# A change to a kernel

A Trainium2 kernel in raw Bass. Each change is traced through the code before it is run; then its result is given, and at the end why.

## The inputs

From the reference program:

~~~python
kernel_name = 'mk_adj_resnorm_d2_adj_r2_35a902'
_drawn_inputs = setup_inputs
def setup_inputs(seed: int=0):
    np.random.seed(seed)
    _w = jnp.asarray
    def _rec_inputs():
        import jax
        import jax.numpy as jnp
        _gk = jax.random.key(seed)
        x = 7.22e-05 + 1 * jax.random.normal(jax.random.fold_in(_gk, 1), (4096, 256), jnp.float32)
        _w = (1.0 + jnp.arange(4096, dtype=jnp.float32)) ** (-0.5)
        _w = _w / _w.mean()
        _pij = jnp.clip(0.00390625 * _w[:, None] * _w[None, :], 0.0, 1.0)
        _a = jax.random.uniform(jax.random.fold_in(_gk, 2), (4096, 4096)) < _pij
        _a = jnp.logical_or(_a, jnp.eye(4096, dtype=bool))
        _af = _a.astype(jnp.float32)
        _af = _af * jax.random.uniform(jax.random.fold_in(_gk, 3), (4096, 4096), jnp.float32, 0.05, 1)
        adj = _af
        return (x, adj)
    x, adj = _rec_inputs()
    def _L0_gnn_setup():
        import jax, jax.numpy as jnp
        import numpy as np
        N = 8192
        F_IN = 256
        F_OUT = 256
        key = jax.random.key(seed)
        k = jax.random.split(key, 6)
        h = jax.random.normal(k[0], (N, F_IN), dtype=jnp.float32)
        adj = jax.random.uniform(k[1], (N, N), dtype=jnp.float32)
        W_neigh = jax.random.normal(k[2], (F_OUT, F_IN), dtype=jnp.float32) * (1.0 / np.sqrt(F_IN))
        b_neigh = jax.random.normal(k[3], (F_OUT,), dtype=jnp.float32) * 0.01
        W_self = jax.random.normal(k[4], (F_OUT, F_IN), dtype=jnp.float32) * (1.0 / np.sqrt(F_IN))
        b_self = jax.random.normal(k[5], (F_OUT,), dtype=jnp.float32) * 0.01
        return {'h': h, 'adj': adj, 'W_neigh': W_neigh, 'b_neigh': b_neigh, 'W_self': W_self, 'b_self': b_self}
    _L0_gnn_all = _L0_gnn_setup()
    _L0_gnn_in = {k: v for k, v in _L0_gnn_all.items() if k in ('W_neigh', 'b_neigh', 'W_self', 'b_self')}
    del _L0_gnn_all
    def _L1_gnn_setup():
        import jax, jax.numpy as jnp
        import numpy as np
        N = 4096
        DIN = 256
        DOUT = 256
        key = jax.random.key(seed)
        k1, k2, k3 = jax.random.split(key, 3)
        x = jax.random.normal(k1, (N, DIN), dtype=jnp.float32)
        adj = jax.random.uniform(k2, (N, N), dtype=jnp.float32)
        W = jax.random.normal(k3, (DIN, DOUT), dtype=jnp.float32) * (1.0 / np.sqrt(DIN))
        b = jnp.zeros((DOUT,), dtype=jnp.float32)
        return {'x': x, 'adj': adj, 'W': W, 'b': b}
    _L1_gnn_all = _L1_gnn_setup()
    _L1_gnn_in = {k: v for k, v in _L1_gnn_all.items() if k in ('W', 'b')}
    del _L1_gnn_all
    return {'x': x, 'adj': adj, 'L0_gnn_W_neigh': _L0_gnn_in['W_neigh'], 'L0_gnn_b_neigh': _L0_gnn_in['b_neigh'], 'L0_gnn_W_self': _L0_gnn_in['W_self'], 'L0_gnn_b_self': _L0_gnn_in['b_self'], 'L1_gnn_W': _L1_gnn_in['W'], 'L1_gnn_b': _L1_gnn_in['b']}
def setup_inputs(seed=0):
    import zlib
    import numpy as np
    out = dict(_drawn_inputs(seed))
    spreads = {'L1_gnn_b': (0.0, 0.1)}
    factors = {'L0_gnn_b_neigh': 8.0, 'L0_gnn_b_self': 8.0}
    for name, (base, spread) in spreads.items():
        noise = np.random.default_rng([zlib.crc32(name.encode()), seed]).standard_normal(out[name].shape)
        drawn = base * np.exp(spread * noise) if base else spread * noise
        out[name] = jnp.asarray(drawn.astype(out[name].dtype))
    for name, factor in factors.items():
        out[name] = (out[name] * factor).astype(out[name].dtype)
    return out
~~~

## The kernel

This version passes the check below. Parts that the changes do not touch are left out, as marked.

~~~python
import numpy as np
import concourse.bass as bass
from concourse import mybir
from contextlib import ExitStack
N = 4096
F = 256
P = 128
FH = F // P
JT = N // P
IB = 512
NB = N // IB
TB = IB // P
UJ = 2
NU = JT // UJ
UW = UJ * IB
RING = 4
XC = 4
WHOLE = XC // UJ
ZOWN = JT - TB
HB = IB // 2
HT = TB // 2
TAIL = NU - RING
WARM = 10
SU = (1, 5, 7, 9, 11, 12, 13)
NS = len(SU)
SRING = 3
T_AT = XC + FH
T_UNITS = (4, 6, 9, 11)
S_AT = T_AT + 2 * NS
QP = 32
QS = IB // QP
EPS_DEG = 1e-5
EPS_NORM = 1e-5
TINY = 1e-35
def build(nc, x_nat, xt_in, adj_in, wn_in, bn_in, ws_in, bs_in, w1_in, b1_in, out):
    f32 = mybir.dt.float32
    f32r = mybir.dt.float32r
    bf16 = mybir.dt.bfloat16
    ALU = mybir.AluOpType
    ACT = mybir.ActivationFunctionType
    AX = mybir.AxisListType
    ctx = ExitStack()
    with ctx:
        def sb(name, shape, dt=f32):
            return ctx.enter_context(nc.sbuf_tensor(name, shape, dt))
        def sem(name):
            return ctx.enter_context(nc.semaphore(name))
        x1_dram = nc.dram_tensor("x1_scratch", [NB, TB, P, F], f32, kind="Internal").ap()
        xs = sb("xs", [P, JT, 2, F], f32r)
        zs = sb("zs", [P, ZOWN, 2, F], f32r)
        raw = sb("raw", [P, RING, UW])
        hi = sb("hi", [P, RING, UW], f32r)
        lo = sb("lo", [P, RING, UW], f32r)
        acc = sb("acc", [P, 2, UW])
        st_hi = sb("st_hi", [P, FH, IB], f32r)
        st_lo = sb("st_lo", [P, FH, IB], f32r)
        xt = sb("xt_sb", [P, FH, IB])
        wn = sb("wn_sb", [P, 2, FH, F], f32r)
        ws = sb("ws_sb", [P, 2, FH, F], f32r)
        w1_hi, w1_lo = xs[:, TB:TB + FH, 0, :], xs[:, TB:TB + FH, 1, :]
        res = sb("res", [P, TB, F])
        tt = sb("tt", [P, TB, F])
        bias0 = sb("bias0", [P, F])
        bias1 = sb("bias1", [P, F])
        unit_mat = sb("unit_mat", [P, P + 3 * QP], bf16)
        block_sums = sb("block_sums", [P, 2 * QS])
        sum_parts = sb("sum_parts", [P, 3, QS], bf16)
        row_sums = sb("row_sums", [P, TB])
        ones = sb("ones", [P, 1])
        marks = sb("marks", [P, 3])
        root_in = sb("root_in", [P, 2 * TB])
        root = sb("root", [P, 2 * TB])
        inv_root = sb("inv_root", [P, 2 * TB])
        newton = sb("newton", [P, 2 * TB])
        rstd = inv_root[:, 0:TB]
        pos = sb("pos", [P, TB])
        rdeg = sb("rdeg", [P, TB])
        d_all = sb("d_all", [P, JT])
        d_cur = sb("d_cur", [P, TB])
        stats = sb("stats", [P, TB, 6])
        mv = sb("mv", [P, TB, 2])
        sums = sb("sums", [P, TB])
        nmean = sb("nmean", [P, TB])
        squares = sb("squares", [P, TB])
        nmr = sb("nmr", [P, TB])
        eps = sb("eps", [P, 1])
        ps_main = [ctx.enter_context(nc.psum_tensor(f"ps_main{i}", [P, FH, IB], f32)) for i in range(2)]
        ps_epi = ctx.enter_context(nc.psum_tensor("ps_epi", [P, TB, 2 * F], f32))
        raw_full = [sem(f"raw_full{s}") for s in range(RING)]
        x_first_full = sem("x_first_full")
        warm_set = sem("warm_set")
        part_ready, late_ready = sem("part_ready"), sem("late_ready")
        x_full = [sem(f"x_full{s}") for s in range(2)]
        wn_full, ws_full, w1_full, bias_full = sem("wn_full"), sem("ws_full"), sem("w1_full"), sem("bias_full")
        xt_full, res_full = sem("xt_full"), sem("res_full")
        z_joined, t_chain, t_ready = sem("z_joined"), sem("t_chain"), sem("t_ready")
        th_ready, tl_ready = sem("th_ready"), sem("tl_ready")
        s_chain, s_ready = sem("s_chain"), sem("s_ready")
        sh_ready, sl_ready = sem("sh_ready"), sem("sl_ready")
        own_ready = sem("own_ready")
        own_zeroed, u_chain, c_ready = sem("own_zeroed"), sem("u_chain"), sem("c_ready")
        tt_stored = sem("tt_stored")
        ones_set = sem("ones_set")
        xh_ready, xl_ready = sem("xh_ready"), sem("xl_ready")
        wh_ready, wl_ready = sem("wh_ready"), sem("wl_ready")
        xth_ready, xtl_ready = sem("xth_ready"), sem("xtl_ready")
        h_ready, l_ready, acc_done = sem("h_ready"), sem("l_ready"), sem("acc_done")
        bias_summed, unit_set, parts_ready = sem("bias_summed"), sem("unit_set"), sem("parts_ready")
        unit_done = sem("unit_done")
        sth_ready, stl_ready = sem("sth_ready"), sem("stl_ready")
        rs_summed, rs_copied = sem("rs_summed"), sem("rs_copied")
        tile_done, tile_read = sem("tile_done"), sem("tile_read")
        root_ready, root_taken = sem("root_ready"), sem("root_taken")
        mean_ready, squares_ready = sem("mean_ready"), sem("squares_ready")
        norm_ready = sem("norm_ready")
        spread_ready, last_rstd = sem("spread_ready"), sem("last_rstd")
        x1_ready, zh_ready, z_ready = sem("x1_ready"), sem("zh_ready"), sem("z_ready")
        half_done, y_ready = sem("half_done"), sem("y_ready")
        dve_chain = sem("dve_chain")
        block = ctx.enter_context(nc.Block())
        def slot(u):
            return u % RING
        def is_last(e):
            return isinstance(e, int) and e == NB - 1
        def is_first(b):
            return isinstance(b, int) and b == 0
        def xt_unit(b):
            return 11 if is_first(b) else 9
        def x_stage(c):
            if c == 0:
                return acc[:, 1, :].rearrange("p (t f) -> p t f", t=XC)
            return (res, tt)[c % 2][:, :, :]
        def w_stage(i):
            return acc[:, 1, i * IB:(i + 1) * IB].rearrange("p (k f) -> p k f", k=FH)
        def wait_x_split(eng, c):
            eng.wait_ge(xl_ready, c + 1)
        def z_tile(t, e):
            if is_last(e):
                return xs[:, t:t + 1]
            return zs[:, bass.ds(e * TB + t, 1)]
        def late_columns(f):
            return ps_main[0][:, f, 0:HB]
        late_rows = xt[:, FH - 1, HB:IB]
        w1_raw = xt[:, FH - 1, 0:F]
        def by_seven(layer, b):
            return layer == 1 and not isinstance(b, int)
        def tile_sums(layer, e, parity, t):
            if layer == 0 or isinstance(e, int) or t < HT:
                own = 0 if layer == 0 or isinstance(e, int) else parity * HT
                return ps_epi[:, own + t, :]
            return ps_main[parity][:, t - HT, :]
        def own_sums(parity, i):
            return ps_epi[:, parity * HT + i // 2, i % 2 * HB:(i % 2 + 1) * HB]
        own_sbuf = xt
        def s_index(b, u):
            return b * NS + (SU.index(u) - NS)
        def s_sums_of(parity, u):
            return acc[:, (SU.index(u) + 1 - parity) % 2, :]
        def s_sum(parity, u, i):
            return s_sums_of(parity, u)[:, i * HB:(i + 1) * HB]
        def s_part(part, u):
            at = S_AT + SU.index(u) % SRING * 4 + part * 2
            return xs[:, at:at + 2].rearrange("p a c f -> p (a c f)")
        def t_part(part, g, k):
            return xs[:, T_AT + 2 * g + k // 2, part, k % 2 * P:(k % 2 + 1) * P]
        def t_group(j):
            return range(2 * j, min(2 * j + 2, NS))
        def moving_weight(layer, part, k):
            if layer == 0:
                return wn[:, part, k, :]
            return (w1_lo if part else w1_hi)[:, k, :]
        def stationary(layer, part, jt, f):
            if layer == 0:
                return xs[:, jt, part, f * P:(f + 1) * P]
            src = zs[:, jt] if jt < ZOWN else xs[:, jt - ZOWN]
            return src[:, part, f * P:(f + 1) * P]
        def layers(eng, one_block, last_epilogue):
            for layer in range(2):
                one_block(layer, 0, 0, None if layer == 0 else (0, NB - 1))
                with eng.Fori(1, NB - 1, 2) as b:
                    one_block(layer, b, 1, (layer, b - 1))
                    one_block(layer, b + 1, 0, (layer, b))
                one_block(layer, NB - 1, 1, (layer, NB - 2))
            last_epilogue((1, NB - 1))
        @block.sync
        def _(sp):
            def load_x(c):
                if c >= 3:
                    wait_x_split(sp, c - 2)
                sp.dma_start(x_stage(c), x_nat[c]).then_inc(x_full[c % 2], 16)
            def load_weights():
                sp.wait_ge(unit_done, WHOLE)
                wait_x_split(sp, 0)
                sp.dma_start(w_stage(1), ws_in).then_inc(ws_full, 16)
                sp.dma_start(w_stage(0), wn_in).then_inc(wn_full, 16)
            def load_biases():
                for dst, src in ((bias0, bn_in), (bias1, b1_in)):
                    sp.dma_start(dst[:, :], src.rearrange("(a n) -> a n", a=1).to_broadcast([P, F]))\
                      .then_inc(bias_full, 16)
            def load_xt(b, u):
                if u != (9 if is_first(b) else 3):
                    return
                sp.dma_start(xt[:, :, :], xt_in[b]).then_inc(xt_full, 16)
            def load_residual(layer, e, stored=NB):
                if layer == 1:
                    sp.wait_ge(tt_stored, (stored + 1) * 16)
                rows = x_nat[e] if layer == 0 else x1_dram[e].rearrange("t p f -> p t f")
                sp.dma_start(res[:, :, :], rows).then_inc(res_full, 16)
            def one_block(layer, b, parity, epi):
                g0 = b * NU + layer * NB * NU
                for u in range(NU):
                    if epi is None and u == 0:
                        sp.dma_start(raw[:, 0, :], adj_in[0, 0]).then_inc(raw_full[0], 16)
                        continue
                    if not (epi is None and u < RING):
                        if epi is None and u - RING < WHOLE:
                            sp.wait_ge(unit_done, u - RING + 1)
                        else:
                            sp.wait_ge(l_ready, g0 + (u - RING + 1))
                        if layer == 0 or (is_first(b) and u < RING):
                            sp.wait_ge(acc_done, g0 + (u - RING + 1))
                    sp.dma_start(raw[:, slot(u), :], adj_in[b, u]).then_inc(raw_full[slot(u)], 16)
                    if layer == 0:
                        load_xt(b, u)
                    if epi is None:
                        if u % 2 == 1 and 1 < u < NU - 1:
                            load_x((u + 1) // 2)
                        if u == 8:
                            load_weights()
                        if u == 12:
                            load_biases()
                    elif layer == 1 and is_last(b) and u == 8:
                        sp.wait_ge(c_ready, NB - 1)
                        sp.dma_start(w1_raw, w1_in[:, FH - 1, :]).then_inc(w1_full, 16)
                    if layer == 1 and u == NU - 2:
                        load_residual(layer, b, NB - 1 if is_first(b) else NB)
                    elif u == 2 and epi is not None and epi[0] == 0:
                        load_residual(*epi)
                        if layer == 1:
                            sp.dma_start(xt[:, :, 0:F], w1_in).then_inc(w1_full, 16)
            def last_epilogue(epi):
                for t in range(HT):
                    sp.wait_ge(x1_ready, (2 * NB - 1) * TB + t + 1)
                    sp.dma_start(out[NB - 1, t], tt[:, t, :]).then_inc(tt_stored, 16)
                sp.wait_ge(y_ready, 1)
                sp.dma_start(out[NB - 1, HT], tt[:, HT, :]).then_inc(tt_stored, 16)
                sp.wait_ge(tt_stored, (2 * NB + TB) * 16)
            layers(sp, one_block, last_epilogue)
        @block.gpsimd
        def _(pool):
            pool.memset(eps[:, :], EPS_NORM)
            pool.memset(ones[:, :], 1.0).then_inc(ones_set, 1)
            pool.memset(marks[:, 0:1], 0.0).then_inc(tt_stored, 16)
            pool.memset(unit_mat[:, :], 0.0).then_inc(unit_set, 1)
            pool.wait_ge(unit_set, 1)
# ... lines 256 to 265 left out
        def _(act):
            def split_hi(dst, src):
                return act.activation(dst, src, ACT.Copy)
            def prologue(b, v):
                if v == xt_unit(b):
                    act.wait_ge(xt_full, (b + 1) * 16)
                    if not is_first(b):
                        act.wait_ge(tile_done, b * TB)
                    split_hi(st_hi[:, :, :], xt[:, :, :]).then_inc(xth_ready, 1)
            def before_unit(n, parity, v):
                if v == 3:
                    act.wait_ge(unit_done, (n + 1) * NU)
                    split_hi(st_hi[:, :, :], ps_main[parity][:, :, :]).then_inc(sth_ready, 1)
            def joined_columns(e, parity):
                act.wait_ge(c_ready, e + 1)
                split_hi(st_hi[:, :, :], ps_main[parity][:, :, :]).then_inc(sth_ready, 1)
            def take_own(e, parity):
                act.wait_ge(own_zeroed, 1)
                act.wait_ge(unit_done, (e + NB) * NU + (SU[-1] + 1))
                act.activation(own_sbuf[:, :, :], ps_epi[:, parity * HT:(parity + 1) * HT, :], ACT.Copy).then_inc(own_ready, 1)
            def t_hi(j):
                gs = t_group(j)
                rows = slice(T_AT + 2 * gs[0], T_AT + 2 * gs[-1] + 2)
                act.wait_ge(t_ready, j + 1)
                split_hi(xs[:, rows, 0, :], acc[:, 1, 0:len(gs) * IB].rearrange("p (a f) -> p a f", f=F))\
                    .then_inc(th_ready, 1)
            def s_hi(b, parity, u):
                act.wait_ge(s_ready, s_index(b, u) + 1)
                split_hi(s_part(0, u), s_sums_of(parity, u)).then_inc(sh_ready, 1)
            def square_tiles(layer, e, parity, pair):
                n = e + layer * NB
                act.wait_ge(mean_ready, n * 2 + (pair + 1))
                for t in (2 * pair, 2 * pair + 1):
                    act.activation(tile_sums(layer, e, parity, t)[:, 0:F], tt[:, t, :], ACT.Square, bias=nmean[:, t:t + 1],
                                   accum_out=squares[:, t:t + 1]).then_inc(squares_ready, 1)
            def norm_tile(n, t):
                if t == 0:
                    act.wait_ge(norm_ready, n + 1)
                act.activation(tt[:, t, :], tt[:, t, :], ACT.Identity, bias=nmr[:, t:t + 1],
                               scale=rstd[:, t:t + 1]).then_inc(x1_ready, 1)
            def z_hi(n, e, t):
                act.wait_ge(x1_ready, n * TB + (t + 1))
                act.activation(z_tile(t, e)[:, 0, 0, :], tt[:, t, :], ACT.Copy,
                               scale=d_cur[:, t:t + 1]).then_inc(zh_ready, 1)
            def after_unit(layer, e, parity, v):
# ... lines 311 to 314 left out
                if w == 11:
                    act.wait_ge(root_ready, n + 1)
                    m = 2 * TB if layer == 0 else TB
                    act.activation(root[:, 0:m], root_in[:, 0:m], ACT.Sqrt).then_inc(root_taken, 1)
                if w == 13:
# ... lines 320 to 335 left out
            def one_block(layer, b, parity, epi):
                g0 = b * NU + layer * NB * NU
                k0 = b * (NU // RING) + layer * NB * (NU // RING)
                for u in range(NU):
                    if epi is None:
                        if u == 0:
                            act.wait_ge(x_first_full, 16)
                            split_hi(xs[:, 0:XC, 0, :], x_stage(0)).then_inc(xh_ready, 1)
                        elif u % 2 == 0:
                            c = u // 2
                            act.wait_ge(x_full[c % 2], 16 * ((c + 1) // 2))
                            split_hi(xs[:, c * XC:(c + 1) * XC, 0, :], x_stage(c)).then_inc(xh_ready, 1)
                        if u == 11:
                            act.wait_ge(ws_full, 16)
                            split_hi(ws[:, 0], w_stage(1)).then_inc(wh_ready, 1)
                        if u == 13:
                            act.wait_ge(wn_full, 16)
                            split_hi(wn[:, 0], w_stage(0)).then_inc(wh_ready, 1)
                    else:
                        if epi[0] == 0:
                            before_unit(epi[1] + epi[0] * NB, 1 - parity, u)
                        if layer == 1 and is_first(b) and u == 6:
                            act.wait_ge(w1_full, 16)
                            split_hi(w1_hi, xt[:, :, 0:F]).then_inc(wh_ready, 1)
                    if layer == 0:
                        prologue(b, u)
                    if epi is None and u < WHOLE:
                        continue
                    act.wait_ge(raw_full[slot(u)], (k0 + (u // RING + 1)) * 16)
                    if not (epi is None and u < RING):
                        act.wait_ge(unit_done, g0 + (u - RING + 1))
                    by_7 = by_seven(layer, b) and u in SU
                    cols = slice(0, UW - HB if by_7 else UW)
                    split_hi(hi[:, slot(u), cols], raw[:, slot(u), cols]).then_inc(h_ready, 1)
                    if epi is not None and epi[0] == 1 and u == 2:
                        take_own(epi[1], 1 - parity)
                    if epi is not None and epi[0] == 1 and u == 3:
                        joined_columns(epi[1], 1 - parity)
                    if by_7:
                        s_hi(b, parity, u)
                    if layer == 1 and is_first(b) and u in T_UNITS:
                        t_hi(T_UNITS.index(u))
                    if epi is not None:
                        after_unit(*epi, 1 - parity, u)
            def last_epilogue(epi):
                def stationary_hi(f):
                    act.wait_ge(half_done, f + 1)
                    split_hi(st_hi[:, f, 0:HB], ps_main[1][:, f, 0:HB]).then_inc(sth_ready, 1)
                def keep_partial(f):
                    act.wait_ge(half_done, f + 1)
                    act.activation(late_columns(f), ps_main[1][:, f, HB:IB], ACT.Copy).then_inc(part_ready, 1)
                def stationary_hi_late(f):
                    act.wait_ge(half_done, FH + f + 1)
                    split_hi(st_hi[:, f, HB:IB], late_columns(f)).then_inc(sth_ready, 1)
                def stationary_whole():
                    act.wait_ge(half_done, 2 * FH)
                    act.activation(late_rows, late_columns(FH - 1), ACT.Copy).then_inc(late_ready, 1)
                def square_root():
                    act.wait_ge(root_ready, 2 * NB)
                    act.activation(root[:, 0:HT], root_in[:, 0:HT], ACT.Sqrt).then_inc(root_taken, 1)
                def square_deviations():
                    act.wait_ge(mean_ready, 2 * (2 * NB - 1) + 1)
                    act.activation(ps_epi[:, HT, 0:F], tt[:, HT, :], ACT.Square, bias=nmean[:, HT:HT + 1],
                                   accum_out=squares[:, HT:HT + 1]).then_inc(squares_ready, 1)
                def deviations():
                    act.wait_ge(squares_ready, (2 * NB - 1) * TB + 1)
                    act.activation(root[:, HT:HT + 1], squares[:, HT:HT + 1], ACT.Sqrt, bias=eps[:, :], scale=1.0 / F)\
                       .then_inc(root_taken, 1)
                    act.wait_ge(spread_ready, 1)
                    act.activation(root[:, TB - 1:TB], mv[:, TB - 1, 1:2], ACT.Sqrt, bias=eps[:, :]).then_inc(root_taken, 1)
                def normalise(h, t):
                    act.wait_ge(norm_ready, 2 * NB + h)
                    if h == 1:
                        act.wait_ge(last_rstd, 1)
                    act.activation(tt[:, t, :], tt[:, t, :], ACT.Identity, bias=nmr[:, t:t + 1],
                                   scale=rstd[:, t:t + 1]).then_inc(x1_ready, 1)
# ... lines 412 to 427 left out
            act.wait_ge(ones_set, 1)
            act.activation(marks[:, 1:2], ones[:, :], ACT.Copy).then_inc(h_ready, WHOLE)
            layers(act, one_block, last_epilogue)
        LINKS = (5 + 2 + 2 * TB + 4, 1 + TB + 4)
        @block.vector
        def _(dve):
            links = [0, 0]
            def link(ins):
                links[0] += 1
                return ins.then_inc(dve_chain, 1)
            def linked(but=0):
                dve.wait_ge(dve_chain, links[1] + links[0] - but)
            def split_lo(dst, src, hi_part):
                return dve.tensor_tensor(dst, src, hi_part.bitcast(f32), ALU.subtract)
            def prologue(b, v, p):
                if (v, p) == (xt_unit(b) + is_first(b), 1):
                    if is_first(b):
                        dve.wait_ge(wh_ready, 1)
                        split_lo(ws[:, 1], w_stage(1), ws[:, 0]).then_inc(wl_ready, 1)
                    dve.wait_ge(xth_ready, b + 1)
                    split_lo(st_lo[:, :, :], xt[:, :, :], st_hi[:, :, :]).then_inc(xtl_ready, 1)
            def begin(layer, e):
                links[0], links[1] = 0, e * LINKS[layer] + (NB * LINKS[0] if layer else 0)
            def sums_to_parts(e, parity, step):
                sums = block_sums[:, 0:QS]
                if step == 0:
                    dve.wait_ge(acc_done, e * NU + NU)
                    link(dve.tensor_reduce(block_sums[:, :], acc[:, parity, :].rearrange("p (c j) -> p c j", j=QP),
                                           AX.X, ALU.add, apply_transpose=True))
# ... lines 457 to 483 left out
            def scale_product(layer, n, t, sums):
                dve.wait_ge(tile_done, n * TB + (t + 1))
                if t == 0:
                    dve.wait_ge(tt_stored, (n + 1) * 16)
                    linked()
                ins = dve.scalar_tensor_tensor(
                    out=tt[:, t, :], in0=sums[:, 0:F], scalar=(rdeg, d_cur)[layer][:, t:t + 1],
                    in1=(bias0, bias1)[layer][:, :], op0=ALU.mult, op1=ALU.add)
                if layer == 1:
                    ins.then_inc(tile_read, 1)
                else:
                    link(ins)
            def add_second(t):
                linked()
                dve.tensor_tensor(tt[:, t, :], ps_epi[:, t, F:2 * F], tt[:, t, :], ALU.add).then_inc(tile_read, 1)
            def add_residual(n, t):
                if t == 0:
                    dve.wait_ge(res_full, (n + 1) * 16)
                dve.wait_ge(tile_read, n * TB + (t + 1))
                link(dve.scalar_tensor_tensor(out=tt[:, t, :], in0=tt[:, t, :], scalar=0.0, in1=res[:, t, :],
                                              op0=ALU.max, op1=ALU.add, accum_out=sums[:, t:t + 1]))
            def negate_means(pair):
                linked()
                at = slice(2 * pair, 2 * pair + 2)
                dve.tensor_scalar(nmean[:, at], sums[:, at], -1.0 / F, None, ALU.mult).then_inc(mean_ready, 1)
            def root_argument(n):
                dve.wait_ge(squares_ready, (n + 1) * TB)
                dve.tensor_scalar(root_in[:, 0:TB], squares[:, :], 1.0 / F, EPS_NORM, ALU.mult, ALU.add)\
                   .then_inc(root_ready, 1)
# ... lines 513 to 527 left out
            def norm_scales(layer, e):
                linked()
                if layer == 0:
                    r_sum = inv_root[:, TB:2 * TB]
                    dve.tensor_tensor(d_cur[:, :], r_sum, pos[:, :], ALU.mult)
                    dve.tensor_tensor(d_all[:, bass.ds(e * TB, TB)], r_sum, pos[:, :], ALU.mult)
                dve.tensor_tensor(nmr[:, :], nmean[:, :], rstd, ALU.mult).then_inc(norm_ready, 1)
            def z_lo(n, e, t):
                dve.wait_ge(zh_ready, n * TB + (t + 1))
                z = z_tile(t, e)
                dve.scalar_tensor_tensor(out=z[:, 0, 1, :], in0=tt[:, t, :], scalar=d_cur[:, t:t + 1],
                                         in1=z[:, 0, 0, :].bitcast(f32), op0=ALU.mult,
                                         op1=ALU.subtract).then_inc(z_ready, 1)
            def join_own(e, p):
                p1, p6, p7, p5 = [own_sbuf[:, i // 2, i % 2 * HB:(i % 2 + 1) * HB] for i in range(4)]
                if p == 0:
                    dve.wait_ge(own_ready, e + 1)
                    dve.tensor_tensor(p6, p1, p6, ALU.add).then_inc(u_chain, 1)
                if p == 1:
                    dve.wait_ge(u_chain, e * 4 + 1)
                    dve.tensor_tensor(p7, p6, p7, ALU.add).then_inc(u_chain, 1)
                if p == 2:
                    dve.tensor_tensor(p6, p6, p5, ALU.add).then_inc(u_chain, 1)
                    dve.wait_ge(u_chain, e * 4 + 2)
                    dve.tensor_tensor(p5, p7, p5, ALU.add).then_inc(u_chain, 1)
            def join_columns(n, e, parity):
                dve.wait_ge(u_chain, e * 4 + 4)
                dve.wait_ge(unit_done, (n + 1) * NU)
                columns = ps_main[parity][:, :, :].rearrange("p f (r i) -> p f r i", i=HB)
                own = own_sbuf[:, :, :].rearrange("p r (f i) -> p f r i", i=HB)
                dve.tensor_tensor(columns, columns, own, ALU.add).then_inc(c_ready, 1)
# ... lines 559 to 578 left out
            def t_lo(j):
                gs = t_group(j)
                rows = slice(T_AT + 2 * gs[0], T_AT + 2 * gs[-1] + 2)
                dve.wait_ge(th_ready, j + 1)
                split_lo(xs[:, rows, 1, :], acc[:, 1, 0:len(gs) * IB].rearrange("p (a f) -> p a f", f=F),
                         xs[:, rows, 0, :]).then_inc(tl_ready, 1)
            def s_sums(b, parity, u):
                k0 = b * (NU // RING) + NB * (NU // RING)
                g = s_index(b, u)
                _, a22, a11, a21 = [raw[:, slot(u), i * HB:(i + 1) * HB] for i in range(4)]
                s1, s2, s3 = [s_sum(parity, u, i) for i in range(3)]
                if SU.index(u) >= 2:
                    dve.wait_ge(sl_ready, g - 1)
                dve.wait_ge(raw_full[slot(u)], (k0 + (u // RING + 1)) * 16)
                dve.tensor_tensor(s3, a11, a21, ALU.subtract).then_inc(s_chain, 1)
                dve.tensor_tensor(s1, a21, a22, ALU.add).then_inc(s_chain, 1)
                dve.wait_ge(s_chain, g * 3 + 1)
                dve.tensor_tensor(s2, a22, s3, ALU.subtract).then_inc(s_chain, 1)
            def s_last_sum(b, parity, u):
                dve.wait_ge(s_chain, s_index(b, u) * 3 + 3)
                dve.tensor_tensor(s_sum(parity, u, 3), raw[:, slot(u), 0:HB], s_sum(parity, u, 1), ALU.subtract)\
                    .then_inc(s_ready, 1)
            def s_lo(b, parity, u):
                dve.wait_ge(sh_ready, s_index(b, u) + 1)
                split_lo(s_part(1, u), s_sums_of(parity, u), s_part(0, u)).then_inc(sl_ready, 1)
            def epilogue(layer, e, parity, v, p):
                n = e + layer * NB
# ... lines 606 to 608 left out
                if (v, p) in ((0, 1), (0, 2), (1, 0), (1, 1)) and layer == 0:
                    sums_to_parts(e, parity, ((0, 1), (0, 2), (1, 0), (1, 1)).index((v, p)))
                if (v, p) in ((2, 1), (2, 2), (3, 0)) and layer == 1:
                    join_own(e, ((2, 1), (2, 2), (3, 0)).index((v, p)))
                if (v, p) == (3, 0) and layer == 1:
                    join_columns(n, e, parity)
                if (v, p) == (3, 1 if layer else 0):
                    dve.wait_ge(sth_ready, n + 1)
                    split_lo(st_lo[:, :, :], ps_main[parity][:, :, :], st_hi[:, :, :]).then_inc(stl_ready, 1)
                if v == 4 and layer == 0:
                    degrees(e, p)
# ... lines 620 to 641 left out
                        z_lo(n, e, 3)
            def one_block(layer, b, parity, epi):
                g0 = b * NU + layer * NB * NU
                def place(u, p):
                    if epi is not None:
                        epilogue(*epi, 1 - parity, u, p)
                    if layer == 0:
                        prologue(b, u, p)
                for u in range(NU):
                    if epi is None:
                        if u % 2 == 0:
                            c = u // 2
                            at = slice(c * XC, (c + 1) * XC)
                            dve.wait_ge(xh_ready, c + 1)
                            split_lo(xs[:, at, 1, :], x_stage(c), xs[:, at, 0, :]).then_inc(xl_ready, 1)
                        if u == 15:
                            dve.wait_ge(bias_summed, 16)
                            dve.wait_ge(bias_full, 32)
                    elif layer == 1 and is_first(b) and u == 6:
                        dve.wait_ge(wh_ready, 3)
                        split_lo(w1_lo, xt[:, :, 0:F], w1_hi).then_inc(wl_ready, 1)
                    place(u, 0)
                    if epi is None and u < WHOLE:
                        dve.wait_ge(raw_full[slot(u)], 16)
                    else:
                        dve.wait_ge(h_ready, g0 + (u + 1))
                        cols = slice(0, UW - HB if by_seven(layer, b) and u in SU else UW)
                        split_lo(lo[:, slot(u), cols], raw[:, slot(u), cols], hi[:, slot(u), cols]).then_inc(l_ready, 1)
                    place(u, 1)
                    if by_seven(layer, b):
                        ahead = [v for v in SU if max(v - 2, 0) == u]
                        slot_taken = u in SU and u + 1 in SU
                        if ahead and not slot_taken:
                            s_sums(b, parity, ahead[0])
                        if u in SU:
                            s_lo(b, parity, u)
                        if ahead and slot_taken:
                            s_sums(b, parity, ahead[0])
                    if layer == 1 and is_first(b):
                        if u in T_UNITS:
                            t_lo(T_UNITS.index(u))
                        if u + 1 in T_UNITS:
                            t_sums(T_UNITS.index(u + 1))
                        if u == NU - 1:
                            dve.memset(ps_epi[:, 0:HT, :], 0.0).then_inc(own_zeroed, 1)
                    if layer == 0:
                        a = acc[:, parity, :]
                        if u == 1:
                            if epi is not None:
                                wait_x_split(dve, 0)
                            dve.tensor_tensor(a, raw[:, slot(0), :], raw[:, slot(1), :], ALU.add)\
                               .then_inc(acc_done, 2)
                        late = 1 if epi is None else 0
                        for v in range(2, NU):
                            if u == min(v + late, NU - 1):
                                dve.wait_ge(acc_done, g0 + v)
                                dve.tensor_tensor(a, a, raw[:, slot(v), :], ALU.add).then_inc(acc_done, 1)
                    place(u, 2)
                    if by_seven(layer, b) and ahead:
                        s_last_sum(b, parity, ahead[0])
                    if epi is None and u == NU - 1:
                        dve.wait_ge(wh_ready, 2)
                        split_lo(wn[:, 1], w_stage(0), wn[:, 0]).then_inc(wl_ready, 1)
                assert epi is None or links[0] == LINKS[epi[0]], links
            def last_epilogue(epi):
# ... lines 707 to 710 left out
                def stationary_lo(f):
                    dve.wait_ge(sth_ready, n + 1 + f)
                    split_lo(st_lo[:, f, 0:HB], ps_main[1][:, f, 0:HB], st_hi[:, f, 0:HB]).then_inc(stl_ready, 1)
                def stationary_lo_late(f):
                    dve.wait_ge(sth_ready, n + 1 + FH + f)
                    split_lo(st_lo[:, f, HB:IB], late_columns(f), st_hi[:, f, HB:IB]).then_inc(stl_ready, 1)
                def statistics(t):
                    linked(but=1 if t % HT == 0 else 0)
                    link(dve.bn_stats(stats[:, t, :], tt[:, t, :]))
                def scaled_rows(t):
                    scale_product(layer, n, t, ps_epi[:, t, :])
                    scale_product(layer, n, t + 1, ps_epi[:, t + 1, :])
                    add_residual(n, t)
                    add_residual(n, t + 1)
                def spreads():
                    statistics(0)
                    statistics(1)
                    linked()
                    dve.bn_aggr(mv[:, 0, :], stats[:, 0, :])
                    link(dve.bn_aggr(mv[:, 1, :], stats[:, 1, :]))
                    linked()
                    dve.tensor_scalar(root_in[:, 0:HT], mv[:, 0:HT, 1], EPS_NORM, None, ALU.add).then_inc(root_ready, 1)
# ... lines 733 to 785 left out
            dve.memset(xs[:, JT - 1, :, :].bitcast(f32), 0.0).then_inc(warm_set, 1)
            dve.memset(marks[:, 2:3], 0.0).then_inc(l_ready, WHOLE)
            layers(dve, one_block, last_epilogue)
        @block.tensor
        def _(pe):
            def product(ps, rows, weight):
                passes = [(st_hi, 0), (st_hi, 1), (st_lo, 0)]
                for k in range(FH):
                    for q, (st, part) in enumerate(passes):
                        last = pe.matmul(ps, st[:, k, rows], weight(part, k),
                                         start=(k == 0 and q == 0), stop=(k == FH - 1 and q == 2))
                return last
            def prologue(b, u):
                t = u - xt_unit(b)
                if 0 <= t < TB and t % 2 == 1:
                    if t == 1:
                        pe.wait_ge(wl_ready, 1)
                        pe.wait_ge(xtl_ready, b + 1)
                    for s in (t - 1, t):
                        product(ps_epi[:, s, F:2 * F], slice(s * P, (s + 1) * P), lambda part, k: ws[:, part, k, :])
            def epilogue(layer, e, parity, u):
                n = e + layer * NB
# ... lines 808 to 815 left out
                if w in (2, 4):
# ... lines 817 to 822 left out
                    for t in (w - 2, w - 1):
                        product(tile_sums(layer, e, parity, t)[:, 0:F], slice(t * P, (t + 1) * P),
                                lambda part, k: moving_weight(layer, part, k)).then_inc(tile_done, 1)
            def seven_products(b, parity, u, g0):
                g, s = SU.index(u), s_index(b, u)
                first, last_s = u == SU[0], u == SU[-1]
                column = [[ps_main[parity][:, f, r * HB:(r + 1) * HB] for f in range(FH)] for r in range(2)]
                p1, p6, p7, p5 = [own_sums(parity, i) for i in range(4)]
                def b_part(q, f):
                    return lambda part: stationary(1, part, u * UJ + q, f)
                def t_of(k):
                    return lambda part: t_part(part, g, k)
                plain = [(p1, b_part(1, 0), 2), (column[0][0], b_part(0, 0), 0), (column[1][0], t_of(3), 1)]
                summed = [(column[0][1], b_part(0, 1), 3), (p5, t_of(0), 0), (p6, t_of(1), 1), (p7, t_of(2), 2)]
                if first:
                    pe.wait_ge(tl_ready, len(T_UNITS))
                pe.wait_ge(h_ready, g0 + (u + 1))
                for i, part in enumerate((0, 1, 0)):
                    if i == 2:
                        pe.wait_ge(l_ready, g0 + (u + 1))
                    mov = (hi, hi, lo)[i]
                    for ps, st, at in plain:
                        pe.matmul(ps, st(part), mov[:, slot(u), at * HB:(at + 1) * HB],
                                  start=(ps is p1 and first and i == 0), stop=(ps is p1 and last_s and i == 2),
                                  skip_group_check=(ps is p1))
                pe.wait_ge(sh_ready, s + 1)
                for i, part in enumerate((0, 1, 0)):
                    if i == 2:
                        pe.wait_ge(sl_ready, s + 1)
                    mov = s_part((0, 0, 1)[i], u)
                    for n, (ps, st, at) in enumerate(summed):
                        last = pe.matmul(ps, st(part), mov[:, at * HB:(at + 1) * HB],
                                         start=(ps is p5 and first and i == 0), stop=(n > 0 and last_s and i == 2),
                                         skip_group_check=(n > 0))
                last.then_inc(unit_done, 1)
            def one_block(layer, b, parity, epi):
                g0 = b * NU + layer * NB * NU
                ps = ps_main[parity]
                ends = layer == 1 and is_last(b)
                if epi is None:
                    pe.wait_ge(warm_set, 1)
                    for _ in range(WARM):
                        pe.matmul(ps_main[1][:, 0, :], xs[:, JT - 1, 0, 0:P], xs[:, JT - 1, :, :].rearrange("p a f -> p (a f)"),
                                  start=True, stop=True)
                elif layer == 0:
                    wait_x_split(pe, 0)
                if layer == 1 and not is_first(b):
                    pe.wait_ge(squares_ready, b * TB + (NB - 1) * TB)
                for u in range(TAIL if ends else NU):
                    if epi is None and u < WHOLE:
                        for q, f in [(q, f) for q in range(UJ) for f in range(FH)]:
                            if (f, q) == (0, 0):
                                pe.wait_ge(x_first_full, 16)
                                pe.wait_ge(raw_full[slot(u)], 16)
                            jt = u * UJ + q
                            last = pe.matmul(ps[:, f, :], x_stage(0)[:, jt, f * P:(f + 1) * P],
                                             raw[:, slot(u), q * IB:(q + 1) * IB], start=(jt == 0), stop=False)
                        last.then_inc(unit_done, 1)
                        continue
                    if layer == 1 and epi[0] == 0:
                        pe.wait_ge(z_ready, UJ * (u + 1))
                    if layer == 1 and epi[0] == 1 and u == 0:
                        pe.wait_ge(wl_ready, 3)
                    if by_seven(layer, b) and u in SU:
                        seven_products(b, parity, u, g0)
                        epilogue(*epi, 1 - parity, u)
                        continue
                    pe.wait_ge(h_ready, g0 + (u + 1))
                    for i, (part, mov) in enumerate(((0, hi), (1, hi), (0, lo))):
                        if epi is None and u % 2 == 0 and i == 0:
                            pe.wait_ge(xh_ready, u // 2 + 1)
                        if epi is None and u % 2 == 0 and i == 1:
                            wait_x_split(pe, u // 2)
                        if i == 2:
                            pe.wait_ge(l_ready, g0 + (u + 1))
                        for f, q in [(f, q) for f in range(FH) for q in range(UJ)]:
                            jt = u * UJ + q
                            cols = slice(q * IB, (q + 1) * IB)
                            last = pe.matmul(ps[:, f, :], stationary(layer, part, jt, f), mov[:, slot(u), cols],
                                             start=(jt == 0 and i == 0), stop=(jt == JT - 1 and i == 2))
                    last.then_inc(unit_done, 1)
                    if epi is not None:
                        epilogue(*epi, 1 - parity, u)
                    if layer == 0:
                        prologue(b, u)
            def last_epilogue(epi):
                n = 2 * NB - 1
                g0 = n * NU
                def half_unit(h, f, u):
                    if (h, f) == (0, 0):
                        pe.wait_ge(z_ready, UJ * (u + 1))
                        pe.wait_ge(l_ready, g0 + (u + 1))
                    if h == 1 and u == TAIL:
                        pe.wait_ge(part_ready, f + 1)
                    for q in range(UJ):
                        jt = u * UJ + q
                        cols = slice(q * IB + h * HB, q * IB + (h + 1) * HB)
                        for i, (part, mov) in enumerate(((0, hi), (0, lo), (1, hi))):
                            last = pe.matmul(ps_main[1 - h][:, f, 0:HB], stationary(1, part, jt, f),
                                             mov[:, slot(u), cols], start=False, skip_group_check=(h == 1),
                                             stop=(jt == JT - 1 and i == 2))
                    if u == NU - 1:
                        last.then_inc(half_done, 1)
                def half_product(h, k):
                    pe.wait_ge(stl_ready, n + 1 + h * FH + k)
                    for t in range(h * HT, (h + 1) * HT):
                        for q, (st, part) in enumerate(((st_hi, 0), (st_hi, 1), (st_lo, 0))):
                            last = pe.matmul(ps_epi[:, t, 0:F], st[:, k, t * P:(t + 1) * P],
                                             moving_weight(1, part, k),
                                             start=(k == 0 and q == 0), stop=(k == FH - 1 and q == 2))
                        if k == FH - 1:
                            last.then_inc(tile_done, 1)
                def whole_product():
                    pe.wait_ge(late_ready, 1)
                    pe.wait_ge(w1_full, 32)
                    for t in range(HT, TB):
                        pe.matmul(ps_epi[:, t, 0:F], late_rows[:, (t - HT) * P:(t - HT + 1) * P], w1_raw,
                                  start=False, stop=True).then_inc(tile_done, 1)
                for f in range(FH):
                    for u in range(TAIL, NU - 1):
                        half_unit(0, f, u)
                for f in range(FH):
                    half_unit(0, f, NU - 1)
                half_unit(1, 0, TAIL)
                half_unit(1, 0, TAIL + 1)
# ... lines 948 to 950 left out
                half_unit(1, 0, TAIL + 3)
                for u in range(TAIL, NU):
                    half_unit(1, 1, u)
                half_product(1, 0)
                whole_product()
            layers(pe, one_block, last_epilogue)
def kernel(x, adj, L0_gnn_W_neigh, L0_gnn_b_neigh, L0_gnn_W_self, L0_gnn_b_self, L1_gnn_W, L1_gnn_b):
# ... lines 958 to 961 left out
    def contraction_rows(w):
        return np.ascontiguousarray(w.reshape(FH, P, F).transpose(1, 0, 2))
    arrays = {
        "x_nat": np.ascontiguousarray(x.reshape(NB, TB, P, F).transpose(0, 2, 1, 3)),
        "xt": np.ascontiguousarray(x.T.reshape(FH, P, NB, IB).transpose(2, 1, 0, 3)),
        "adj_t": np.ascontiguousarray(adj.T.reshape(NU, UJ, P, NB, IB).transpose(3, 0, 2, 1, 4))
                   .reshape(NB, NU, P, UW),
        "wn": contraction_rows(as_np(L0_gnn_W_neigh).T),
        "bn": as_np(L0_gnn_b_neigh),
        "ws": contraction_rows(as_np(L0_gnn_W_self).T),
        "bs": as_np(L0_gnn_b_self),
        "w1": contraction_rows(as_np(L1_gnn_W)),
# ... lines 974 to 976 left out
    args = [nc.dram_tensor(name, a.shape, mybir.dt.from_np(a.dtype), kind="ExternalInput").ap()
            for name, a in arrays.items()]
    out = nc.dram_tensor("out", (NB, TB, P, F), mybir.dt.float32, kind="ExternalOutput").ap()
# ... lines 980 to 983 left out
~~~

## The check

Each version is built for the chip and then run in the instruction-level simulator with its race detector on. The run must end, and the outputs must be finite and agree with the reference within bounds. A version can fail by a data race, a semaphore race, a deadlock, NaN or inf, wrong values, a read of memory that it has not written, or a refusal by the build. The simulator fills memory that was never written with NaN and refuses most reads of bytes that still belong to an earlier tile. The race detector takes semaphore waits and drains, with what follows from them, as order. Queue order serves between TensorE's matmuls and transposes, except in the row-tile case below; on another engine it does not order a compute instruction's write after an earlier compute instruction's read, whatever the distance. It also counts as data races, when nothing orders them, two engines on one PSUM bank and 32-partition quadrant, reads included; two matmuls from different row tiles of one tiling mode into one bank and quadrant; and two Pool instructions in which different Q7 cores both read or both write the same 16 partitions, the cores being counted from each operand's start partition. A wait on an engine's compute instruction covers its earlier compute instructions. Most reads of SBUF or PSUM bytes last written under another tensor's name are refused, padding included.

## Change 1, to the kernel above

~~~diff
--- before.py
+++ after.py
@@ -21,11 +21,14 @@
 HT = TB // 2
 TAIL = NU - RING
 WARM = 10
-SU = (1, 5, 7, 9, 11, 12, 13)
+SU = (1, 2, 5, 6, 7, 9, 10, 12, 13)
 NS = len(SU)
 SRING = 3
+KEPT_FIRST = (4, 6, 8, 10, 11)
+KEPT = (0, 3, 4, 8, 11)
+NK = len(KEPT)
 T_AT = XC + FH
-T_UNITS = (4, 6, 9, 11)
+T_UNITS = (2, 4, 6, 9, 11)
 S_AT = T_AT + 2 * NS
 QP = 32
 QS = IB // QP
@@ -46,6 +49,7 @@
         def sem(name):
             return ctx.enter_context(nc.semaphore(name))
         x1_dram = nc.dram_tensor("x1_scratch", [NB, TB, P, F], f32, kind="Internal").ap()
+        lo_dram = nc.dram_tensor("lo_scratch", [NB, NK, P, UW], f32r, kind="Internal").ap()
         xs = sb("xs", [P, JT, 2, F], f32r)
         zs = sb("zs", [P, ZOWN, 2, F], f32r)
         raw = sb("raw", [P, RING, UW])
@@ -100,6 +104,7 @@
         own_ready = sem("own_ready")
         own_zeroed, u_chain, c_ready = sem("own_zeroed"), sem("u_chain"), sem("c_ready")
         tt_stored = sem("tt_stored")
+        lo_stored, lo_full = sem("lo_stored"), sem("lo_full")
         ones_set = sem("ones_set")
         xh_ready, xl_ready = sem("xh_ready"), sem("xl_ready")
         wh_ready, wl_ready = sem("wh_ready"), sem("wl_ready")
@@ -144,6 +149,14 @@
         w1_raw = xt[:, FH - 1, 0:F]
         def by_seven(layer, b):
             return layer == 1 and not isinstance(b, int)
+        def kept(b):
+            if is_first(b):
+                return KEPT_FIRST
+            return () if isinstance(b, int) else KEPT
+        def kept_count(b, u):
+            return (b * NK + (kept(b).index(u) + 1)) * 16
+        def lead(v):
+            return v - 1 if v - 1 in SU and v - 2 not in range(1, NU) else max(v - 2, 0)
         def tile_sums(layer, e, parity, t):
             if layer == 0 or isinstance(e, int) or t < HT:
                 own = 0 if layer == 0 or isinstance(e, int) else parity * HT
@@ -159,7 +172,10 @@
         def s_sum(parity, u, i):
             return s_sums_of(parity, u)[:, i * HB:(i + 1) * HB]
         def s_part(part, u):
-            at = S_AT + SU.index(u) % SRING * 4 + part * 2
+            s = SU.index(u) % SRING
+            if s == SRING - 1:
+                return (wn, ws)[part][:, :, :, :].rearrange("p a k f -> p (a k f)")
+            at = S_AT + s * 4 + part * 2
             return xs[:, at:at + 2].rearrange("p a c f -> p (a c f)")
         def t_part(part, g, k):
             return xs[:, T_AT + 2 * g + k // 2, part, k % 2 * P:(k % 2 + 1) * P]
@@ -220,6 +236,14 @@
                         if layer == 0 or (is_first(b) and u < RING):
                             sp.wait_ge(acc_done, g0 + (u - RING + 1))
                     sp.dma_start(raw[:, slot(u), :], adj_in[b, u]).then_inc(raw_full[slot(u)], 16)
+                    if layer == 0 and u - RING in kept(b):
+                        sp.dma_start(lo_dram[b, kept(b).index(u - RING)], lo[:, slot(u), :]).then_inc(lo_stored, 16)
+                    if layer == 1 and u - RING + 1 in kept(b):
+                        v = u - RING + 1
+                        if is_first(b) and v == KEPT_FIRST[0]:
+                            sp.wait_ge(lo_stored, (NB - 1) * NK * 16)
+                        sp.wait_ge(h_ready, g0 + (v + 1))
+                        sp.dma_start(lo[:, slot(v), :], lo_dram[b, kept(b).index(v)]).then_inc(lo_full, 16)
                     if layer == 0:
                         load_xt(b, u)
                     if epi is None:
@@ -666,11 +690,16 @@
                     else:
                         dve.wait_ge(h_ready, g0 + (u + 1))
                         cols = slice(0, UW - HB if by_seven(layer, b) and u in SU else UW)
-                        split_lo(lo[:, slot(u), cols], raw[:, slot(u), cols], hi[:, slot(u), cols]).then_inc(l_ready, 1)
+                        if layer == 0 and u - RING in kept(b):
+                            dve.wait_ge(lo_stored, kept_count(b, u - RING))
+                        if layer == 1 and u in kept(b):
+                            dve.memset(marks[:, 2:3], 0.0).then_inc(l_ready, 1)
+                        else:
+                            split_lo(lo[:, slot(u), cols], raw[:, slot(u), cols], hi[:, slot(u), cols]).then_inc(l_ready, 1)
                     place(u, 1)
                     if by_seven(layer, b):
-                        ahead = [v for v in SU if max(v - 2, 0) == u]
-                        slot_taken = u in SU and u + 1 in SU
+                        ahead = [v for v in SU if lead(v) == u]
+                        slot_taken = ahead and len([v for v in SU if u <= v < ahead[0]]) == 2
                         if ahead and not slot_taken:
                             s_sums(b, parity, ahead[0])
                         if u in SU:
@@ -893,7 +922,9 @@
                             pe.wait_ge(xh_ready, u // 2 + 1)
                         if epi is None and u % 2 == 0 and i == 1:
                             wait_x_split(pe, u // 2)
-                        if i == 2:
+                        if i == 2 and layer == 1 and u in kept(b):
+                            pe.wait_ge(lo_full, kept_count(b, u))
+                        elif i == 2:
                             pe.wait_ge(l_ready, g0 + (u + 1))
                         for f, q in [(f, q) for f in range(FH) for q in range(UJ)]:
                             jt = u * UJ + q
~~~

### Trace

1. Hunks in order.
 - `SU` grows to nine units, so `NS` = 9. `KEPT_FIRST`, `KEPT` and `NK` = 5 are new, and `T_UNITS` gains 2. `S_AT` becomes 6 + 18 = 24.
 - New DRAM tensor `lo_dram` [8, 5, 128, 1024] in f32r.
 - New semaphores `lo_stored` and `lo_full`.
 - Helpers `kept`, `kept_count` and `lead`.
 - `s_part`: ring slot 2 moves into `wn` (hi) and `ws` (lo).
 - SP: layer 0 stores `lo` slots to `lo_dram`; layer 1 loads them back.
 - DVE: waits on `lo_stored`; for kept units of layer 1 a memset of `marks` replaces `split_lo`. `ahead` and `slot_taken` are reworded.
 - PE: kept units of layer 1 wait on `lo_full` instead of `l_ready`.

2. Space and shapes. T rows are `xs` 6..23. The s parts of ring slots 0 and 1 are rows 24..27 and 28..31, ending at JT = 32. `wn` is [P, 2, 2, 256], which flattens to 1024 = UW, in f32r like the other parts. No SBUF is added. `w1_hi` and `w1_lo` keep rows 4..5.

3. Is an s part overwritten while PE still reads it? `s_hi` for unit u follows ACT's `act.wait_ge(unit_done, g0 + (u - RING + 1))`, so units up to u-4 are done. The units three places apart are 6 after 1, 7 after 2, 9 after 5, 10 after 6, 12 after 7 and 13 after 9. Across the block edge they are 17 after 10, 18 after 12 and 21 after 13. Every gap is at least 4, so that ACT wait closes it. `s_lo` waits on `sh_ready` and inherits the order.

4. Are `wn` and `ws` free at their first reuse, at layer 1, b = 1, u = 5? Their last use as weights belongs to layer 0. The e = 7 epilogue products run in layer 1, b = 0, at early units, before later `unit_done` increments. ACT at b = 1, u = 5 has waited past those increments. The bytes keep their names and are fully rewritten before `seven_products` reads them.

5. `lead` by hand: 1→0, 2→1, 5→3, 6→4, 7→5, 9→7, 10→8, 12→10, 13→11, all distinct. `slot_taken` is true only at u = 5 for 7 (units 5 and 6 pending), and there `s_lo` comes first. For indices 2 and up, `s_sums` waits `sl_ready` at g - 1. Index 0 at u = 0 reuses the `acc` half of old unit 12; `h_ready` g0+1 implies `unit_done` g0-3, hence unit 12 is finished. Index 1 at u = 1 reuses that of unit 13; `h_ready` g0+2 implies `unit_done` g0-2, which includes 13. At the first trip, b = 1, `t_lo(4)` at u = 11 of b = 0 precedes the `l_ready` of unit 12, which comes back through PE and ACT. The `acc` halves also alternate, since nine is odd and parity flips.

6. T sums now start at u = 1. Group 0 needs units 1 and 2 (z tiles 2..5) and group 4 needs unit 13 (tiles 26, 27), all produced before layer 1. `t_hi(0)` writes `xs` rows 6..9 at u = 2, when `unit_done` is only known to be g0-1. The one layer-0 unit possibly outstanding is 15, which reads rows 30 and 31, so the rows are disjoint. `acc[:, 1, :]` was read by the `tensor_reduce` at place (0, 1). Its later linked steps, and the body of `t_sums`, are partly left out.

7. Kept data. Layer 0 stores 5 at b = 0 and 5 for each of b = 1..6, 35 in all. SP's wait is (8-1)*5*16 = 560 = 35*16, so the DRAM reads follow the stores. Sets and indices agree between layers, and SP iterations u = v+4 and u = v+3 stay below 16 for v = 11.

8. Is `lo` written before a store reads it? At u = v+4, SP has waited `l_ready` ≥ g0+v+1. Before a layer-1 load, `h_ready` ≥ g0+v+1 implies `unit_done` for v-4, so the old reader is gone. The replacement memset follows `h_ready`, so `l_ready` still means that ACT has read `raw`. Earlier `s_sums` precede it on DVE. None of these waits makes a cycle: raw v is already issued when SP waits for its hi part.

9. Does each wait on `lo_stored` stand for its own store? All stores increment one semaphore by 16. At b = 0, the store of unit 4 is issued at SP u = 8 and that of unit 6 at SP u = 10. The second needs `l_ready` ≥ 7 and `acc_done` ≥ 7, and both are reached when DVE ends u = 7. DVE takes `dve.wait_ge(lo_stored, kept_count(b, u - RING))`, value 16, only at u = 8. SP waits for no `lo_stored` value in between. So both stores may be in flight when the wait for 16 is taken. In the middle blocks, units 3 and 4 are stored at SP u = 7 and 8, needing `l_ready` up to g0+5, while DVE waits for the first only at u = 7.

10. Does the shared SP queue supply the order? The Trainium skill's DMA page says completion is not FIFO per issuing engine. It adds that two DMAs in flight on one semaphore can let a wait pass before the first has fully landed. The wait for 16 can thus be met by increments of different stores, and `split_lo` may overwrite `lo` slot 0 while unit 4's store is still reading it.

11. Same question for `lo_full`. In a middle block, load 3 is issued at SP u = 6 after `h_ready` ≥ g0+4. Load 4 is issued at u = 7 after `h_ready` ≥ g0+5 and `l_ready` ≥ g0+4. ACT's hi part of unit 4 needs only `unit_done` ≥ g0+1, and the DVE memset for unit 3 needs no load. So load 4 can be issued before load 3 lands. PE's `pe.wait_ge(lo_full, kept_count(b, u))` for unit 3, at (5b+2)*16, can be met partly by load 4. Units 10 and 11 of b = 0 have the same shape. By contrast `raw_full` has one semaphore per slot and `x_full` alternates two; `bias_full` is shared but waited on only at its total of 32.

12. Weighing. Indices, rings, space and wait cycles close. The finding is a partial-count wait on a semaphore with several DMAs outstanding, on `lo_stored` already in block 0 and again on `lo_full`. The data hazards on `lo` follow from it. A detector that checks which increments can meet a wait should meet it first, as a semaphore race. The remaining doubt is whether the detector treats DMAs of one queue as ordered. The forecast is a failure by semaphore race.

Verdict before the run: it fails with a semaphore race (chance of passing: 14 in 100).

### Result

The version was refused by the build.

~~~text
ValueError: only gpsimd can initiate dmas that cast (dtypes that differ, or float32r to float32r), but attempted to cast in_=AP(tensor=SBTensorHandle(name='lo', shape=VecI64([128, 4, 1024]), dtype=dt.float32r, base_partition=0, manual_sbuf_range=None, manual_base_name=None, donated_from=None), offset=0, ap=[[4096, 128], [1, 1024]], const_val=None, runtime_checks=(), dep_tracking_offset=None) to out=AP(tensor=DRamTensorHandle(name='lo_scratch', shape=VecI64([8, 5, 128, 1024]), dtype=dt.float32r, base_partition=0, manual_sbuf_range=None, manual_base_name=None, donated_from=None), offset=0, ap=[[1024, 128], [1, 1024]], const_val=None, runtime_checks=(), dep_tracking_offset=None)
  line 201, in build: @block.sync
  line 272, in _: layers(sp, one_block, last_epilogue)
  line 195, in layers: one_block(layer, 0, 0, None if layer == 0 else (0, NB - 1))
  line 240, in one_block: sp.dma_start(lo_dram[b, kept(b).index(u - RING)], lo[:, slot(u), :]).then_inc(lo_stored, 16)
~~~

## Trying a fix

The message names the store in the sync block: `in_` is a view of `lo`, `out` a view of `lo_scratch`, shapes [128, 4, 1024] and [8, 5, 128, 1024], both float32r. Only gpsimd may start a float32r-to-float32r DMA, and the change issues `sp.dma_start(lo_dram[b, kept(b).index(u - RING)], ...)` from SP. The `f32r` types of `lo` and `lo_dram` set it off; the load back has the same types. Both sides must be float32, so `lo_dram` becomes `f32` and `lo` is bitcast, copying the same bytes on the same queue. The refusal also hid the fault of trace steps 9 to 11: partial waits on `lo_stored` and `lo_full` with two DMAs outstanding. One semaphore per kept index, counted `(b + 1) * 16`, supplies that order.

~~~diff
--- before.py
+++ after.py
@@ -50,5 +50,5 @@
             return ctx.enter_context(nc.semaphore(name))
         x1_dram = nc.dram_tensor("x1_scratch", [NB, TB, P, F], f32, kind="Internal").ap()
-        lo_dram = nc.dram_tensor("lo_scratch", [NB, NK, P, UW], f32r, kind="Internal").ap()
+        lo_dram = nc.dram_tensor("lo_scratch", [NB, NK, P, UW], f32, kind="Internal").ap()
         xs = sb("xs", [P, JT, 2, F], f32r)
         zs = sb("zs", [P, ZOWN, 2, F], f32r)
@@ -105,5 +105,6 @@
         own_zeroed, u_chain, c_ready = sem("own_zeroed"), sem("u_chain"), sem("c_ready")
         tt_stored = sem("tt_stored")
-        lo_stored, lo_full = sem("lo_stored"), sem("lo_full")
+        lo_stored = [sem(f"lo_stored{i}") for i in range(NK)]
+        lo_full = [sem(f"lo_full{i}") for i in range(NK)]
         ones_set = sem("ones_set")
         xh_ready, xl_ready = sem("xh_ready"), sem("xl_ready")
@@ -154,6 +155,6 @@
                 return KEPT_FIRST
             return () if isinstance(b, int) else KEPT
-        def kept_count(b, u):
-            return (b * NK + (kept(b).index(u) + 1)) * 16
+        def kept_wait(sems, b, u):
+            return sems[kept(b).index(u)], (b + 1) * 16
         def lead(v):
             return v - 1 if v - 1 in SU and v - 2 not in range(1, NU) else max(v - 2, 0)
@@ -238,11 +239,14 @@
                     sp.dma_start(raw[:, slot(u), :], adj_in[b, u]).then_inc(raw_full[slot(u)], 16)
                     if layer == 0 and u - RING in kept(b):
-                        sp.dma_start(lo_dram[b, kept(b).index(u - RING)], lo[:, slot(u), :]).then_inc(lo_stored, 16)
+                        i = kept(b).index(u - RING)
+                        sp.dma_start(lo_dram[b, i], lo[:, slot(u), :].bitcast(f32)).then_inc(lo_stored[i], 16)
                     if layer == 1 and u - RING + 1 in kept(b):
                         v = u - RING + 1
                         if is_first(b) and v == KEPT_FIRST[0]:
-                            sp.wait_ge(lo_stored, (NB - 1) * NK * 16)
+                            for stored in lo_stored:
+                                sp.wait_ge(stored, (NB - 1) * 16)
                         sp.wait_ge(h_ready, g0 + (v + 1))
-                        sp.dma_start(lo[:, slot(v), :], lo_dram[b, kept(b).index(v)]).then_inc(lo_full, 16)
+                        i = kept(b).index(v)
+                        sp.dma_start(lo[:, slot(v), :].bitcast(f32), lo_dram[b, i]).then_inc(lo_full[i], 16)
                     if layer == 0:
                         load_xt(b, u)
@@ -692,5 +696,5 @@
                         cols = slice(0, UW - HB if by_seven(layer, b) and u in SU else UW)
                         if layer == 0 and u - RING in kept(b):
-                            dve.wait_ge(lo_stored, kept_count(b, u - RING))
+                            dve.wait_ge(*kept_wait(lo_stored, b, u - RING))
                         if layer == 1 and u in kept(b):
                             dve.memset(marks[:, 2:3], 0.0).then_inc(l_ready, 1)
@@ -924,5 +928,5 @@
                             wait_x_split(pe, u // 2)
                         if i == 2 and layer == 1 and u in kept(b):
-                            pe.wait_ge(lo_full, kept_count(b, u))
+                            pe.wait_ge(*kept_wait(lo_full, b, u))
                         elif i == 2:
                             pe.wait_ge(l_ready, g0 + (u + 1))
~~~

Both DMAs now see float32 on each side. Each kept index is stored or loaded once per block and waited for in that block, so seven stores reach (NB - 1) * 16 = 112. Eight more semaphores are the added cost. Remaining risks are the left-out `t_sums` and accuracy; a pass is likelier than not. Chance of passing: 70 in 100.

The patched version passed the check.

The pass confirms that the build accepts the float32 copies and that the detector raises nothing; on a chip the patched version was not run. The patch cures the refusal and keeps both transfers on SP, giving up eight semaphores and no part of the change. The split of `lo_stored` and `lo_full` was never tested alone, so the run does not prove that the shared semaphores would have failed. The sentence "Both sides must be float32" is stricter than the rule, under which gpsimd may issue the float32r copy; float32 ends are what lets SP keep it.

## Why change 1 failed

The rule that decides is the dtype rule for the issuing queue: a DMA that counts as a cast must come from gpsimd, and equal dtypes do not exempt float32r. The Trainium skill's DMA page gives the reason: a float32r source is read as float32, so a float32r destination always casts. Before the change, the printed SP DMAs touched only f32 tiles such as `raw`, `res` and `tt`; f32r tiles were written by compute instructions.

The trace in hindsight. Step 1 noted "New DRAM tensor `lo_dram` [8, 5, 128, 1024] in f32r" and "SP: layer 0 stores `lo` slots to `lo_dram`", but no later step asked whether SP may issue that DMA. Steps 7 to 11 treated both transfers as legal copies and examined only their counts, indices and order. The unchecked assumption was that equal dtypes mean no cast. The tile is declared `f32r`, the queue is `sp`, and the DMA page that step 10 cites names float32r destinations as casts, so the refusal could be derived before the run.

Steps 9 to 11 describe a separate weakness. An increment that a wait did not count is safe if it is ordered after the wait or after the increments counted, and those steps find neither for two DMAs in flight. The race is likely but no run showed it: the first version was never simulated, and the patched version gives each kept index its own semaphore. Step 12 ranked this race first although a build refusal precedes any simulation. The counts in steps 3, 5 and 7 hold on recount.

To carry over. When a change adds a DMA, check the dtypes of both ends against the issuing queue before tracing its order: dtypes that differ, and float32r to float32r, count as a cast, which only gpsimd may issue.
